# A change to a kernel

A Trainium2 kernel in raw Bass. Each change is traced through the code before it is run; then its result is given, and at the end why.

## The inputs

The reference program's inputs, by name, type and shape:

~~~text
L0_attn_x: float32 [1, 2048, 128]
L0_attn_Wq: float32 [16, 128, 64]
L0_attn_Wk: float32 [16, 128, 64]
L0_attn_Wv: float32 [16, 128, 64]
L0_attn_Wp: float32 [1024, 128]
L0_attn_bp: float32 [128]
L0_attn_rel_table: float32 [33, 16]
L0_ffn_w_gate: float32 [352, 128]
L0_ffn_w_up: float32 [352, 128]
L0_ffn_w_down: float32 [128, 352]
~~~

## The kernel

This version passes the check below. Parts that the changes do not touch are left out, as marked.

~~~python
from contextlib import ExitStack
import concourse.bass as bass
from concourse import mybir
F32 = mybir.dt.float32
F16 = mybir.dt.float16
BF16 = mybir.dt.bfloat16
I32 = mybir.dt.int32
ALU = mybir.AluOpType
ACT = mybir.ActivationFunctionType
AX = mybir.AxisListType
RMAX = bass.bass_isa.ReduceOp.max
P = 128
T = 2048
C = 128
H = 16
D = 64
I = 352
BLOCK = 16
MAX_REL = 16
NT = T // P
NC4 = T // 512
NCH = T // 256
BAND = P + MAX_REL
VW = 2 * D + 2
BIG = 2.0 ** 100
MASK = -(2.0 ** 64)
LINE = 2 * P + MAX_REL
EPS = 1e-5
GROUPS = []
# ... lines 30 to 33 left out
NG = len(GROUPS)
LAST_GROUP = [max(g for g in range(NG) if GROUPS[g][0] == c) for c in range(NCH)]
def group_columns(g):
    _, tiles = GROUPS[g]
    return tiles[-1][1] + tiles[-1][2]
def band_regions(g):
    c, tiles = GROUPS[g]
    out = []
    for j, col, _ in tiles:
        if j == 2 * c:
            out.append((col, BAND, 0))
        if j == 2 * c + 1:
            out.append((col, P, 0))
        if j == 2 * c - 1:
            out.append((col, MAX_REL, P))
    return out
BANDED = [g for g in range(NG) if band_regions(g)]
def banded_through(g):
    return sum(1 for x in BANDED if x <= g)
def max_items(tiles):
    items = [([(i, 512 * n, 512, 0)], [4 * i + n]) for i in tiles for n in range((i + 1) // 4)]
    items += [([(i, 512 * ((i + 1) // 4), 384, 0)], [4 * i + (i + 1) // 4]) for i in tiles if i % 4 == 2]
    for keys in (256, 128):
        pair = [i for i in tiles if (i + 1) % 4 == keys // P]
        items.append(([(i, 512 * ((i + 1) // 4), keys, keys * n) for n, i in enumerate(pair)],
                      [4 * i + (i + 1) // 4 for i in pair]))
    return items
NM0 = len(max_items(range(NT // 2)))
MAX_ITEMS = max_items(range(NT // 2)) + max_items(range(NT // 2, NT))
NM = len(MAX_ITEMS)
assert NM % 2 == 0
HI_LAG, LO_LAG, LAG = 1, 2, 4
NR = 4
MAX_AT = 2
SPLIT_SLOT = 12
PEEL = 7
BANK_USES = {1: ("proj", 1, 3), 4: ("mb", 0, 2), 6: ("mb", 0, 3), 10: ("mb", 1, 0), 11: ("mb", 1, 1),
             14: ("proj", 2, 0), 18: ("proj", 2, 1), 19: ("proj", 2, 2)}
ODD_USES = {7: ("tr", 0, 0), 13: ("tr", 0, 1), 16: ("tr", 0, 2)}
EVEN_USES = {5: ("tr", -1, 3), 7: ("v", 2, 0), 9: ("v", 2, 1), 13: ("v", 2, 2), 16: ("v", 2, 3)}
FIRST_HEAD = {**BANK_USES, **EVEN_USES, 4: (None, 0, 0), 0: ("proj", 1, 0), 1: ("proj", 1, 1), 2: ("proj", 1, 2),
              3: ("proj", 1, 3), 5: ("mb", 0, 2), 6: ("mb", 0, 3)}
ITEM_COUNTS = [2, 1, 2, 1, 1, 2, 2, 2, 2, 3, 2, 2, 1, 2, 2, 2, 1, 2, 2, 2]
ITEMS_AT = [list(range(sum(ITEM_COUNTS[:k]), sum(ITEM_COUNTS[:k + 1]))) for k in range(NG)]
assert sum(ITEM_COUNTS) == NM
FIRST_COUNTS = [6, 5, 5, 5, 5] + [2] * 5 + [2, 2, 3, 2, 2, 2, 2, 3, 2, 2]
assert sum(FIRST_COUNTS[:5]) == NM - NM0 and sum(FIRST_COUNTS[5:]) == sum(ITEM_COUNTS[:NG - MAX_AT])
def slot_items(u, heads):
    h, s = divmod(u, NG)
    if h == 0:
        a = sum(FIRST_COUNTS[:s]) + NM0
        return [divmod(n, NM) for n in range(a, a + FIRST_COUNTS[s])]
    head = h if s < MAX_AT else h + 1
    return [(head, n) for n in ITEMS_AT[(s - MAX_AT) % NG]] if head < heads else []
LAST_FIRST_USE = ("mb", 0, 1)
def bank_use(u, heads=10 ** 9):
    h, s = divmod(u, NG)
    uses = FIRST_HEAD if h == 0 else {**BANK_USES, **(ODD_USES if h % 2 else EVEN_USES)}
    kind, dh, c = uses.get(s, (None, 0, 0))
    hh = h + dh
    if kind is None or hh < 0 or hh >= heads:
        return None
    return kind, hh, c
def use_before(u, heads):
    u -= 1
    while u >= 0 and not bank_use(u, heads):
        u -= 1
    return bank_use(u, heads) if u >= 0 else LAST_FIRST_USE
def layer_kernel(nc, x, wq, wk, wv, wp, bp, rel_table, w_gate, w_up, w_down, out):
    band_dram = nc.dram_tensor("band_scratch", (2, H, LINE), F32, kind="Internal").ap()
    with ExitStack() as ctx:
        def sb(name, shape, dt=F32):
            return ctx.enter_context(nc.sbuf_tensor(name, shape, dt))
        def pb(name, cols):
            return ctx.enter_context(nc.psum_tensor(name, [P, cols], F32))
        def sem(name):
            return ctx.enter_context(nc.semaphore(name))
        st = [pb("scoresT0", 1024), pb("scoresT1", 1024)]
        mx = pb("max_scores", 1024)
        ov = pb("out_acc", 512)
        misc = pb("misc", 512)
        xb = sb("x_tokens", [P, NT, C])
        xt = sb("x_channels", [P, T])
        vo = sb("v_then_out", [P, H, NT * VW // 2])
        v16 = vo[:].rearrange("p h n -> p (h n)").bitcast(F16).rearrange("p (n w) -> p n w", w=VW)
        bias_keys = sb("bias_keys", [P, H, BAND])
        bias_max = sb("bias_max", [P, H, BAND], BF16)
        wqk = [sb(f"wqk{p}", [P, P]) for p in range(2)]
        w_units = sb("w_units", [P, P])
        w_scaled = sb("w_scaled", [P, P])
        w16 = sb("w_parts", [P, 2, 2, P], F16)
        x16 = sb("x_parts", [P, 2, T], F16)
        vs = [sb(f"v_head{p}", [P, NT * VW], F16) for p in range(2)]
        t_hi = sb("qk_hi", [P, T], F16)
        t_lo = sb("qk_lo", [P, T], F16)
        ops = sb("score_operands", [P, 8, T], F16)
        ma = [ops[:, p, :] for p in (0, 1)]
        sa = [ops[:, 2 + p, :] for p in (0, 1)]
        mb = [ops[:, 4 + p, :] for p in (0, 1)]
        sc = [ops[:, 6 + p, :] for p in (0, 1)]
        pr = sb("probs", [P, NR, 1024])
        pp = sb("probs_parts", [P, 8, 1024], F16)
        ph = [pp[:, b, :] for b in range(4)]
        pl = [pp[:, 4 + b, :] for b in range(4)]
        on = sb("out_pair", [P, NT, P])
        mxp = sb("max_parts", [P, NT, 4])
        mxt = sb("max_tiles", [P, NT])
        m16 = sb("max16", [P, NT], F16)
        mx_top = sb("mx_top", [P, 1])
        rden = sb("rden", [P, 2])
        id32 = sb("id32", [P, P])
        id16 = sb("id16", [P, P], F16)
        idb = sb("idb", [P, P], BF16)
        table = sb("table", [P, H])
        pick = sb("pick", [P, 2 * MAX_REL])
        stat = sb("stat", [P, 9])
        big = sb("largest", [P, 9])
        k8 = sb("scales", [P, 22])
        wv16 = sb("wv_parts", [P, 2, H * D], F16)
        wraw, wgu = xt[:, 0:6 * C + I], xt[:, 6 * C + I:6 * C + 3 * I]
        late = 6 * C + 3 * I
# ... lines 155 to 187 left out
        v_bank = [st[0][:, 0:512], st[0][:, 512:1024], st[1][:, 0:512], st[1][:, 512:1024]]
        first_bank = [mx[:, 0:512], mx[:, 512:1024], ov[:, 0:512], misc[:, 0:512]]
        def ot(pair):
            v = vo[:].rearrange("p (q two) n -> p q (two n)", two=2)
            return v[:, bass.ds(pair, 1), 0:T].rearrange("p q n -> p (q n)")
# ... lines 193 to 205 left out
        w_mul, w_high, w_low = sem("w_mul"), sem("w_high"), sem("w_low")
        w_place = sem("w_place")
        w_units_ready, x_high, x_low = sem("w_units_ready"), sem("x_high"), sem("x_low")
        w_loaded = [sem("w_loaded0"), sem("w_loaded1")]
        v_loaded = [sem("v_loaded0"), sem("v_loaded1")]
        proj_ready, qk_hi, qk_lo = sem("proj_ready"), sem("qk_hi_done"), sem("qk_lo_done")
        shuf = [sem(f"shuffled{c}") for c in range(2)]
        mx_filled, mx_reduced, m16_ready = sem("mx_filled"), sem("mx_reduced"), sem("m16_ready")
        mxt_ready = sem("mxt_ready")
        mb_ready, mb_done = sem("mb_ready"), sem("mb_done")
        st_ready, exp_done, hi_done, lo_done = sem("st_ready"), sem("exp_done"), sem("hi_done"), sem("lo_done")
        pv_done, rden_ready, norm_done = sem("pv_done"), sem("rden_ready"), sem("norm_done")
        tr_ready, tr_done = sem("tr_ready"), sem("tr_done")
        out_sem = sem("out_sem")
        y_ps, y_sb, yt_ps, res_rd, var_rd, std_rd = (sem(n) for n in ("y_ps", "y_sb", "yt_ps", "res_rd", "var_rd", "std_rd"))
        hround, hround_pool, z_rd = sem("hround"), sem("hround_pool"), sem("z_rd")
        xq_rd, xqt_ps, xqt_rd, gu_ps, silu_rd, hid_rd, hscale_rd, ha_rd, hr_rd, hq_rd, hqt_ps, hqt_rd, z_ps, fin_rd = (
            sem(n) for n in ("xq_rd", "xqt_ps", "xqt_rd", "gu_ps", "silu_rd", "hid_rd", "hscale_rd", "ha_rd", "hr_rd",
                             "hq_rd", "hqt_ps", "hqt_rd", "z_ps", "fin_rd"))
        def at(i, h, per, k):
            return i * (2 * per) + (h * per + k)
        def held(eng, value):
            if not isinstance(value, int):
                eng.compute_val(value)
            return value
        def load_w(sp, i, h):
            p = h % 2
            for n, w in enumerate((wq, wk)):
                src = w[bass.ds(i * 2 + h, 1), :, :].rearrange("o c d -> (o c) d")
                sp.dma_start(wqk[p][:, D * n:D * n + D], src).then_inc(w_loaded[p], 16)
        def shuffle(sp, i, h, half):
            p = h % 2
            parts = held(sp, at(i, h, NC4, 2 * half + 2))
            free = held(sp, at(i, h - 1, NG, 0)) if h >= 2 else 0
            cols = slice(1024 * half, 1024 * half + 1024)
            sp.wait_ge(qk_lo, parts)
            if h >= 2:
                sp.wait_ge(st_ready, free)
            both = ops[0:D, 2 + p:8:4, cols]
            sp.dma_start(both, t_hi[D:P, cols].rearrange("p (o n) -> p o n", o=1).to_broadcast([D, 2, 1024]))\
                .then_inc(shuf[half], 16)
            for dst, src in ((ma[p][0:D], t_hi[0:D]), (ma[p][D:P], t_hi[0:D]), (sa[p][D:P], t_lo[D:P]),
                             (mb[p][0:D], t_lo[0:D])):
                sp.dma_start(dst[:, cols], src[:, cols]).then_inc(shuf[half], 16)
        def load_v(sp, i, h):
            p = h % 2
            sp.wait_ge(v_lo, NC4 * (i + h // 2 + 1))
            if h >= 2:
                sp.wait_ge(pv_done, at(i, h - 1, NG, 0))
            pair = v16[:, NT * (h - p):NT * (h - p) + 2 * NT, :].rearrange("p (t two) w -> p t two w", two=2)
            sp.dma_start(vs[p][:].rearrange("p (t w) -> p t w", w=VW), pair[:, :, p, :]).then_inc(v_loaded[p], 16)
        def fetch(sp, i, h, more=True):
            shuffle(sp, i, h, 0)
            if more:
                if h == 1:
                    sp.wait_ge(proj_ready, NC4)
                else:
                    sp.wait_ge(w_low, at(i, h - 1, 1, 0))
                load_w(sp, i, h + 1)
            shuffle(sp, i, h, 1)
            load_v(sp, i, h)
        def misc_free(pe, i, event):
            kind, h, c = event
            if kind == "proj":
                pe.wait_ge(qk_lo, at(i, h, NC4, c + 1))
            elif kind == "mb":
                pe.wait_ge(mb_done, at(i, h, NC4, c + 1))
            elif kind == "v":
                pe.wait_ge(v_lo, (i + h // 2) * NC4 + c + 1)
            else:
                pe.wait_ge(tr_done, i * NC4 + ((h - 1) // 2 * NC4 + c + 1))
        def project(pe, i, h, c):
            p = h % 2
            cols = slice(512 * c, 512 * c + 512)
            if h == 0:
                pe.wait_ge(w_loaded[0], 32)
                pe.matmul(first_bank[c], wqk[0][:], xt[:, cols], start=True, stop=True).then_inc(proj_ready, 1)
                return
            pe.wait_ge(w_low, at(i, h, 1, 0))
            for n, (a, b) in enumerate(((0, 0), (0, 1), (1, 0))):
                last = pe.matmul(misc[:, 0:512], w16[:, p, a, :], x16[:, b, cols], start=(n == 0), stop=(n == 2))
            last.then_inc(proj_ready, 1)
        def project_v(pe, i, h, c, bank=None):
            bank = misc[:, 0:512] if bank is None else bank
            q = i + h // 2
            for n in range(4):
                t = slice((4 * c + n) * P, (4 * c + n) * P + P)
                for k, (a, b) in enumerate(((0, 0), (0, 1), (1, 0))):
                    last = pe.matmul(bank[:, P * n:P * n + P], x16[:, a, t], wv16[:, b, P * q:P * q + P],
                                     start=(k == 0), stop=(k == 2))
            last.then_inc(v_ready, 1)
        def max_fill(pe, i, h, n):
            p = h % 2
            segs, _ = MAX_ITEMS[n]
            pe.wait_ge(shuf[0 if n < NM0 else 1], i * 160 + 80 * (h + 1))
            if h or n >= 2:
                pe.wait_ge(mx_reduced, at(i, h, NM, n - 1))
            bank = mx[:, 512 * (n % 2):512 * (n % 2) + 512]
            for t, key, keys, col in segs:
                end = (t + 1) * P
                own = key <= t * P < key + keys
                beside = not own and key <= t * P - MAX_REL < key + keys
                last = pe.matmul(bank[:, col:col + keys], ma[p][:, t * P:t * P + P], sa[p][:, key:key + keys],
                                 start=True, stop=not (own or beside))
                if own:
                    a = max(key, t * P - MAX_REL) if t else 0
                    b0 = a - (t * P - MAX_REL)
                    last = pe.matmul(bank[:, col + a - key:col + end - key], idb[:],
                                     bias_max[:, bass.ds(i * 2 + h, 1), b0:BAND].rearrange("p o n -> p (o n)"),
                                     start=False, stop=True)
                if beside:
                    a = t * P - MAX_REL
                    last = pe.matmul(bank[:, col + a - key:col + keys], idb[:],
                                     bias_max[:, bass.ds(i * 2 + h, 1), 0:MAX_REL].rearrange("p o n -> p (o n)"),
                                     start=False, stop=True)
            last.then_inc(mx_filled, 1)
        def spread_max(pe, i, h, c):
            pe.wait_ge(m16_ready, at(i, h, 2, c // 2 + 1))
            for n in range(4):
                t = 4 * c + n
                last = pe.matmul(misc[:, P * n:P * n + P], m16[:, t:t + 1].to_broadcast([P, P]), id16[:],
                                 start=True, stop=True)
            last.then_inc(mb_ready, 1)
        def scores(pe, i, h, g):
            p, b = h % 2, g % 2
            c, tiles = GROUPS[g]
            if h or g >= 2:
                pe.wait_ge(exp_done, at(i, h, NG, g - 1))
            pe.wait_ge(mb_done, at(i, h, NC4, c // 2 + 1))
            for j, col, w in tiles:
                q0 = 256 * c + 256 - w
                o = st[b][:, col:col + w]
                keys = slice(j * P, j * P + P)
                pe.matmul(o, sa[p][:, keys], ma[p][:, q0:q0 + w], start=True, stop=False)
                last = pe.matmul(o, sc[p][:, keys], mb[p][:, q0:q0 + w], start=False, stop=True)
            last.then_inc(st_ready, 1)
        def weigh(pe, i, h, g):
            p, b = h % 2, g % 4
            c, tiles = GROUPS[g]
            first = g == 0 or GROUPS[g - 1][0] != c
            if first:
                pe.wait_ge(v_loaded[p], i * 16 + (h // 2 + 1) * 16)
                if h or c:
                    pe.wait_ge(norm_done, at(i, h, NCH, c))
            pe.wait_ge(lo_done, at(i, h, NG, g + 1))
            start = first
            for j, col, w in tiles:
                v_hi1 = vs[p][:, j * VW:j * VW + D + 1]
                v_low = vs[p][:, j * VW + D + 1:j * VW + 2 * D + 1]
                for n in range(w // P):
                    a = n + 2 - w // P
                    o = ov[:, a * (D + 1):a * (D + 1) + D + 1]
                    end = j == 2 * c + a
                    pe.matmul(o, ph[b][:, col + P * n:col + P * n + P], v_hi1, start=start, stop=False,
                              skip_group_check=True)
                    start = False
                    pe.matmul(o, pl[b][:, col + P * n:col + P * n + P], v_hi1, start=False, stop=end,
                              skip_group_check=True)
                    last = pe.matmul(o[:, 0:D], ph[b][:, col + P * n:col + P * n + P], v_low, start=False, stop=end,
                                     skip_group_check=True)
            last.then_inc(pv_done, 1)
        def turn_out(pe, i, h, c):
            pe.wait_ge(norm_done, at(i, h, NCH, 2 * c + 2))
            for n in range(4):
                last = pe.transpose(misc[:, P * n:P * n + P], on[:, 4 * c + n, :], id32[:])
            last.then_inc(tr_ready, 1)
        def qk_high(act, i, h, c):
            act.wait_ge(proj_ready, at(i, h, NC4, c + 1))
            if h:
                act.wait_ge(shuf[c // 2], i * 160 + 80 * h)
            act.activation(t_hi[:, 512 * c:512 * c + 512], misc[:, 0:512] if h else first_bank[c], ACT.Copy,
                           scale=s_p if h else s_q).then_inc(qk_hi, 1)
        V_SCALE = 2.0 ** -15 / C
        def v_high(act, i, h, c, bank=None):
            bank = misc[:, 0:512] if bank is None else bank
            q = i + h // 2
            act.wait_ge(v_ready, NC4 * q + c + 1)
            n = 2 * (NT * q + 4 * c)
            act.activation(v16[:, n:n + 8, 0:D], bank.rearrange("p (n d) -> p n d", d=D), ACT.Copy, scale=V_SCALE).then_inc(v_hi, 1)
        def v_low(v, i, h, c, bank=None):
            bank = misc[:, 0:512] if bank is None else bank
            q = i + h // 2
            v.wait_ge(v_hi, NC4 * q + c + 1)
            n = 2 * (NT * q + 4 * c)
            v.scalar_tensor_tensor(v16[:, n:n + 8, D + 1:2 * D + 1], bank.rearrange("p (n d) -> p n d", d=D), V_SCALE,
                                   v16[:, n:n + 8, 0:D], ALU.mult, ALU.subtract).then_inc(v_lo, 1)
        def keep_max(v, i, h, c):
            v.wait_ge(mb_ready, at(i, h, NC4, c + 1))
            if h:
                v.wait_ge(st_ready, at(i, h - 1, NG, 1))
            v.tensor_copy(mb[h % 2][D:P, 512 * c:512 * c + 512], misc[D:P, 0:512]).then_inc(mb_done, 1)
        def keep_out(v, i, h, c):
            v.wait_ge(tr_ready, i * NC4 + ((h - 1) // 2 * NC4 + c + 1))
            v.tensor_copy(ot(i + (h - 1) // 2)[:, 512 * c:512 * c + 512], misc[:, 0:512]).then_inc(tr_done, 1)
        def add_bands(v, i, h, g):
            v.wait_ge(st_ready, at(i, h, NG, g + 1))
            bias = bias_keys[:, bass.ds(i * 2 + h, 1), :]
            own = [col for col, n, b0 in band_regions(g) if b0 == 0]
            beside = [col for col, n, b0 in band_regions(g) if b0 == P]
            for col in beside:
                s = st[g % 2][:, col:col + MAX_REL]
                last = v.tensor_tensor(s, s, bias[:, :, P:BAND].rearrange("p o n -> p (o n)"), ALU.add)
            if own:
                s = st[g % 2][:, own[0]:own[0] + 512].rearrange("p (o n) -> p o n", o=2)[:, :, 0:BAND]
                last = v.tensor_tensor(s, s, bias.to_broadcast([P, 2, BAND]), ALU.add)
            last.then_inc(band_done, 1)
        def exps(act, i, h, g):
            if g in BANDED:
                act.wait_ge(band_done, at(i, h, len(BANDED), banded_through(g)))
            else:
                act.wait_ge(st_ready, at(i, h, NG, g + 1))
            if h or g >= NR:
                act.wait_ge(lo_done, at(i, h, NG, g - NR + 1))
            n = group_columns(g)
            act.activation(pr[:, g % NR, 0:n], st[g % 2][:, 0:n], ACT.Exp, scale=exp_scale).then_inc(exp_done, 1)
        def prob_high(act, i, h, g):
            act.wait_ge(exp_done, at(i, h, NG, g + 1))
            if h or g >= 4:
                act.wait_ge(pv_done, at(i, h, NG, g - 3))
            n = group_columns(g)
            act.activation(ph[g % 4][:, 0:n], pr[:, g % NR, 0:n], ACT.Copy).then_inc(hi_done, 1)
# ... lines 427 to 440 left out
        def prob_low(pool, i, h, g):
            pool.wait_ge(hi_done, at(i, h, NG, g + 1))
            n = group_columns(g)
            pool.tensor_tensor(pl[g % 4][:, 0:n], pr[:, g % NR, 0:n], ph[g % 4][:, 0:n], ALU.subtract).then_inc(lo_done, 1)
        def qk_low(v, i, h, c):
            v.wait_ge(qk_hi, at(i, h, NC4, c + 1))
            cols = slice(512 * c, 512 * c + 512)
            v.scalar_tensor_tensor(t_lo[:, cols], misc[:, 0:512] if h else first_bank[c], s_p if h else s_q, t_hi[:, cols], ALU.mult, ALU.subtract)\
                .then_inc(qk_lo, 1)
        def max_reduce(v, i, h, n):
            segs, outs = MAX_ITEMS[n]
            v.wait_ge(mx_filled, at(i, h, NM, n + 1))
            keys, a = segs[0][2], 512 * (n % 2)
            flat = mxp[:].rearrange("p t n -> p (t n)")
            if len(segs) == 1:
                dst, src = flat[:, outs[0]:outs[0] + 1], mx[:, a:a + keys]
            else:
                dst = flat[:, outs[0]:outs[1] + 1:outs[1] - outs[0]]
                src = mx[:, a:a + 2 * keys].rearrange("p (s k) -> p s k", k=keys)
            v.tensor_reduce(dst, src, AX.X, ALU.max).then_inc(mx_reduced, 1)
        def max_combine(v, i, h, half):
            rows = slice(NT // 2 * half, NT // 2 * half + NT // 2)
            v.wait_ge(mx_reduced, at(i, h, NM, NM if half else NM0))
            v.tensor_reduce(mxt[:, rows], mxp[:, rows, :], AX.X, ALU.max).then_inc(mxt_ready, 1)
            v.wait_ge(mxt_ready, at(i, h, 2, half + 1))
            if h:
                v.wait_ge(mb_ready, at(i, h - 1, NC4, 2 * half + 2))
            v.tensor_scalar(m16[:, rows], mxt[:, rows], 2.0 ** -21, None, ALU.mult, ALU.max, accum_out=mx_top[:]).then_inc(m16_ready, 1)
        def normalise(v, i, h, c):
            v.wait_ge(pv_done, at(i, h, NG, LAST_GROUP[c] + 1))
            o = ov[:, 0:2 * (D + 1)].rearrange("p (a d) -> p a d", a=2)
            if h or c:
                v.wait_ge(norm_done, at(i, h, NCH, c))
            v.reciprocal(rden[:].rearrange("p (a o) -> p a o", o=1), o[:, :, D:D + 1]).then_inc(rden_ready, 1)
            v.wait_ge(rden_ready, at(i, h, NCH, c + 1))
            if h >= 2:
                v.wait_ge(tr_ready, i * NC4 + ((h - 2) // 2 * NC4 + c // 2 + 1))
            v.scalar_tensor_tensor(on[:, 2 * c:2 * c + 2, D * (h % 2):D * (h % 2) + D], o[:, :, 0:D], un_v,
                                   rden[:].rearrange("p (a o) -> p a o", o=1).to_broadcast([P, 2, D]),
                                   ALU.mult, ALU.mult).then_inc(norm_done, 1)
        def lagged(u, lag):
            return divmod(u - lag, NG)
        def slot(engine, eng, i, u, begin=0, end=10 ** 9):
# ... lines 484 to 486 left out
            old = lambda lag: begin <= u - lag < end
            use = bank_use(u, heads)
            items = slot_items(u, heads)
            if engine == "pe":
                if here:
                    scores(eng, i, h, s)
                for head, n in items[:1]:
                    max_fill(eng, i, head, n)
                if use:
                    misc_free(eng, i, use_before(u, heads))
                    {"proj": project, "mb": spread_max, "tr": turn_out, "v": project_v}[use[0]](eng, i, use[1], use[2])
                if old(LAG):
                    weigh(eng, i, *lagged(u, LAG))
                for head, n in items[1:]:
                    max_fill(eng, i, head, n)
            elif engine == "act":
                if here:
                    exps(eng, i, h, s)
                if use and use[0] in ("proj", "v"):
                    {"proj": qk_high, "v": v_high}[use[0]](eng, i, use[1], use[2])
                if old(HI_LAG):
                    prob_high(eng, i, *lagged(u, HI_LAG))
            elif engine == "pool":
                if old(LO_LAG):
                    prob_low(eng, i, *lagged(u, LO_LAG))
                if s == SPLIT_SLOT and h + 2 < heads:
                    split_w(eng, i, h + 2)
            elif engine == "dve":
# ... lines 515 to 518 left out
                if old(LAG) and (u - LAG) % NG in LAST_GROUP:
                    hh, g = lagged(u, LAG)
                    normalise(eng, i, hh, LAST_GROUP.index(g))
                for head, n in items[1:]:
                    max_reduce(eng, i, head, n)
                for head, n in items:
                    if n in (NM0 - 1, NM - 1):
                        max_combine(eng, i, head, n // (NM - 1))
                if use:
                    {"proj": qk_low, "mb": keep_max, "tr": keep_out, "v": v_low}[use[0]](eng, i, use[1], use[2])
        def beside_last_head(engine, eng, u):
            if engine == "dve" and NG + 1 <= u < NG + 21:
                part, step = divmod(u - NG - 1, 10)
                cols = slice(0, 6 * C) if part == 0 else slice(6 * C, 6 * C + I)
                if part == step == 0:
                    eng.wait_ge(t_in, 16 * 7)
                    eng.wait_ge(st_ready, (H - 1) * NG)
                else:
                    eng.wait_ge(wquant, 10 * part + step)
                fp4_step(eng, wraw[:, cols], wraw[:, cols], wa, wb, cols.stop - cols.start, step).then_inc(wquant, 1)
            first = 2 * NG - H // 2 + 1
            if engine == "pe" and first <= u <= 2 * NG:
                if u == first:
                    eng.wait_ge(tr_done, (H // 2 - 1) * NC4 + 1)
                    eng.wait_ge(mx_reduced, H * NM)
                attend(eng, 0, mx[:, 0:512], u - first, u - first + 1)
            if engine == "act" and u == 2 * NG + 1:
                keep_y(eng, 0, mx[:, 0:512])
            if engine == "pe" and 2 * NG + 2 <= u <= 2 * NG + 4:
                turn_weights(eng, u - 2 * NG - 2)
            if engine == "act" and 2 * NG + 2 <= u <= 2 * NG + 4:
                keep_weights(eng, u - 2 * NG - 2)
        def attend(pe, c, bank, first=0, end=H // 2):
            for k in range(first, end):
                last = pe.matmul(bank, wp_sb[:, k, :],
                                 vo[:].rearrange("p (a two) n -> p a (two n)", two=2)[:, k, 512 * c:512 * c + 512],
                                 start=(k == 0), stop=(k == H // 2 - 1))
            if end == H // 2:
                last.then_inc(y_ps, 1)
        def keep_y(act, c, bank):
            act.wait_ge(y_ps, c + 1)
            if c:
                act.wait_ge(yt_ps, c)
            act.activation(yt, bank, ACT.Copy).then_inc(y_sb, 1)
        WEIGHT_BANK = (512, 0, 512)
# ... lines 564 to 578 left out
        def keep_weights(act, n):
            act.wait_ge(wt_ready, n + 1)
            a = WEIGHT_BANK[n]
            if n < 2:
                act.activation(wgu[:, I * n:I * n + I], mx[:, a:a + I], ACT.Copy).then_inc(wt_done, 1)
            else:
                act.activation(wd[:, 0:2, :].rearrange("p k c -> p (k c)"), mx[:, a:a + 2 * C], ACT.Copy)
                act.activation(wd[0:I - 2 * P, 2, :], mx[0:I - 2 * P, a + 2 * C:a + 3 * C], ACT.Copy).then_inc(wt_done, 1)
        def steps(engine, eng):
            for u in range(H * NG + 6):
                slot(engine, eng, 0, u, begin=0, end=H * NG)
                if u >= (H - 2) * NG + PEEL:
                    beside_last_head(engine, eng, u - (H - 2) * NG)
        def fp4_step(v, src, dst, a, b, n, step):
            scales = amax[:, 0:n // BLOCK], qscale[:, 0:n // BLOCK], qinv[:, 0:n // BLOCK]
            if step < 4:
                return fp4_scale_step(v, src, *scales, n, step)
            if step == 4:
                return fp4_divide(v, src, a, scales[2], n)
            if step < 9:
                return fp4_round_step(v, a, b, n, step - 5)
            return fp4_multiply(v, a, dst, scales[1], n)
        def blocks(t, n):
            return t[:, 0:n].rearrange("p (b e) -> p b e", e=BLOCK)
        def wide(t, n):
            return t.rearrange("p (b o) -> p b o", o=1).to_broadcast([P, n // BLOCK, BLOCK])
        def fp4_scales(v, src, most, scale, inverse, n, link):
            for step in range(4):
                link(fp4_scale_step(v, src, most, scale, inverse, n, step))
        def fp4_scale_step(v, src, most, scale, inverse, n, step):
            if step == 0:
                return v.tensor_reduce(most, blocks(src, n), AX.X, ALU.max, apply_absolute_value=True)
            if step == 1:
                return v.tensor_scalar(scale, most, 1.0 / 6.0, 1e-12, ALU.mult, ALU.max)
            if step == 2:
                return v.reciprocal(most, scale)
            return v.tensor_scalar(inverse, most, 1.0 - 2.0 ** -22, None, ALU.mult)
        def fp4_divide(eng, src, a, inverse, n):
            return eng.tensor_tensor(blocks(a, n), blocks(src, n), wide(inverse, n), ALU.mult)
        def fp4_round(v, a, b, n, link):
            for step in range(4):
                link(fp4_round_step(v, a, b, n, step))
        def fp4_round_step(v, a, b, n, step):
            a, b = a[:, 0:n], b[:, 0:n]
            if step == 0:
                return v.tensor_scalar(b.bitcast(I32), a.bitcast(I32), 0x7F800000, None, ALU.bitwise_and)
            if step == 1:
                return v.tensor_scalar(b, b, 1.0, 1.5 * 2.0 ** 22, ALU.max, ALU.mult)
            return v.tensor_tensor(a, a, b, ALU.add if step == 2 else ALU.subtract)
        def fp4_multiply(eng, a, dst, scale, n):
            return eng.tensor_tensor(blocks(dst, n), blocks(a, n), wide(scale, n), ALU.mult)
        NH = 2 * I
        def tile_pair(t, k):
            return t[:, NH * k:NH * k + NH]
        def half_scale(t, k):
            return t[:, NH // BLOCK * k:NH // BLOCK * (k + 1)]
        STAT_SET, PICK_SET, IDS_SET, ROWS_SET, MAX_SET, V_SET = 2, 7, 12, 10, 13, 17
# ... lines 636 to 638 left out
        def _(sp):
# ... lines 640 to 647 left out
            sp.dma_start(wv_sb.rearrange("c (h d) -> c h d", h=H), wv.rearrange("h c d -> c h d")).then_inc(wv_in, 16)
            load_w(sp, 0, 1)
            sp.wait_ge(band_out, 16)
            for s, dst, done in ((1, bands_in.rearrange("p (h c) -> p h c", h=H), band_in), (0, keys_in_sb.rearrange("p (h c) -> p h c", h=H), keys_in)):
                line = bass.AP(tensor=band_dram.tensor, offset=s * H * LINE, ap=[[1, P], [LINE, H], [1, BAND]])
                sp.dma_start(dst, line).then_inc(done, 16)
            shuffle(sp, 0, 0, 0)
            shuffle(sp, 0, 0, 1)
            load_v(sp, 0, 0)
            fetch(sp, 0, 1)
            sp.wait_ge(w_place, 1)
            for n, w in enumerate((w_gate, w_up)):
                for t in range(3):
                    rows = min(P, I - P * t)
                    sp.dma_start(wraw[0:rows, C * (3 * n + t):C * (3 * n + t) + C], w[P * t:P * t + rows, :]).then_inc(t_in, 16)
            sp.dma_start(wraw[:, 6 * C:6 * C + I], w_down).then_inc(t_in, 16)
            for h in range(2, H):
                fetch(sp, 0, h, more=h + 1 < H)
            o = out[0].rearrange("(q t p) c -> q p t c", p=P, t=4)
            for c in range(NC4):
                sp.wait_ge(fin_rd, c + 1)
                sp.dma_start(o[c], res2.rearrange("p (t c) -> p t c", t=4)).then_inc(out_sem, 16)
            sp.wait_ge(out_sem, 16 * NC4)
        @block.gpsimd
        def _(pool):
            pool.memset(id32[:], 0.0).then_inc(consts, 1)
            pool.memset(stat[:], 0.0).then_inc(consts, 1)
            pool.memset(pick[:], 0.0).then_inc(consts, 1)
# ... lines 676 to 690 left out
            pool.tensor_copy(idb[:], id32[:]).then_inc(consts, 1)
            pool.tensor_copy(id16[:], id32[:]).then_inc(consts, 1)
            pool.memset(mxp[:], -BIG).then_inc(consts, 1)
            for p in range(2):
# ... lines 695 to 704 left out
            pool.wait_ge(small_in, 32)
            pool.tensor_tensor(xb[:], xb[:], bp_sb[:].rearrange("p (o c) -> p o c", o=1).to_broadcast([P, NT, C]),
                               ALU.add).then_inc(xbp_ready, 1)
            pool.wait_ge(proj_ready, NC4)
# ... lines 709 to 726 left out
        def _(act):
            act.dma_start(table[0:2 * MAX_REL + 1, :], rel_table).then_inc(table_in, 16)
            for c in range(NC4):
                act.wait_ge(xt_ready, c + 1)
                act.activation(xt[:, 512 * c:512 * c + 512], st[c % 2][:, 0:512], ACT.Copy).then_inc(xt_done, 1)
            act.dma_start(bp_sb[:], bp.rearrange("(o c) -> o c", o=1).to_broadcast([P, C])).then_inc(small_in, 16)
            act.dma_start(wp_sb[:], wp.rearrange("(q p) c -> p q c", p=P)).then_inc(small_in, 16)
            act.wait_ge(scales_ready, 1)
# ... lines 735 to 754 left out
            def root():
                roots[0] += 1
                act.wait_ge(var_rd, roots[0])
                act.activation(rstd[:], ve[:], ACT.Sqrt).then_inc(std_rd, 1)
            def silu(c, t):
                act.wait_ge(gu_ps, 4 * c + t + 1)
                if c:
                    act.wait_ge(ha_rd, 2 * c - 1 + t // 2)
                act.activation(hid[:, I * t:I * t + I], st[t % 2][:, 0:I], ACT.Silu).then_inc(silu_rd, 1)
            def keep_hid(c, k):
                act.wait_ge(hqt_ps, 2 * c + k + 1)
                if c and k == 0:
                    act.wait_ge(z_ps, c)
                for n in range(2):
                    act.activation(hqt[:, 512 * n + 256 * k:512 * n + 256 * k + 256], mx[:, 256 * n:256 * n + 256], ACT.Copy)
                act.activation(hqt[0:rest, 1024 + 256 * k:1024 + 256 * k + 256], mx[0:rest, 512:768], ACT.Copy)\
                    .then_inc(hqt_rd, 1)
            rest = I - 2 * P
            for c in range(NC4 + 2):
                if c < NC4:
# ... lines 775 to 777 left out
                    act.wait_ge(xqt_ps, c + 1)
                    act.activation(xqt, misc[:, 0:512], ACT.Copy).then_inc(xqt_rd, 1)
                if c >= 2:
                    root()
# ... lines 782 to 792 left out
        def _(pe):
            pe.wait_ge(consts, PICK_SET)
            pe.wait_ge(table_in, 16)
            pe.matmul(misc[0:H, 0:2 * MAX_REL], table[0:2 * MAX_REL + 1, :], pick[0:2 * MAX_REL + 1, :],
                      start=True, stop=True).then_inc(band_ps, 1)
            for c in range(NC4):
                pe.wait_ge(x_in[c], 16)
# ... lines 800 to 805 left out
            for c in range(NC4):
                pe.wait_ge(xt_done, c + 1)
                project(pe, 0, 0, c)
            pe.wait_ge(x_low, 1)
            pe.wait_ge(wv_low, 1)
            for c in range(NC4):
                project_v(pe, 0, 0, c, v_bank[c])
            pe.wait_ge(consts, IDS_SET)
            pe.wait_ge(bmax_ready, 1)
            pe.wait_ge(qk_lo, NC4)
            for n in range(NM0):
                max_fill(pe, 0, 0, n)
            for c in range(2):
                if c:
                    misc_free(pe, 0, ("mb", 0, c - 1))
                spread_max(pe, 0, 0, c)
            pe.wait_ge(v_lo, NC4)
            steps("pe", pe)
            pe.wait_ge(exp_done, H * NG)
            pe.wait_ge(tr_done, H // 2 * NC4)
            pe.wait_ge(norm_done, H * NCH)
            def turn_y(c):
                pe.wait_ge(y_sb, c + 1)
                if c:
                    pe.wait_ge(res_rd, c)
                    pe.wait_ge(xqt_rd, c)
                for n in range(4):
                    last = pe.transpose(misc[:, P * n:P * n + P], yt[:, P * n:P * n + P], id32[:])
                last.then_inc(yt_ps, 1)
            def gate_up(c, t):
                b = st[t % 2]
                if t == 0:
                    pe.wait_ge(y_sb, min(c + 2, NC4))
                if 4 * c + t >= 2:
                    pe.wait_ge(hid_rd, 4 * c + t - 1)
                pe.matmul(b[:, 0:I], xqt[:, P * t:P * t + P], wgu[:, 0:I], start=True, stop=True)
                pe.matmul(b[:, 512:512 + I], xqt[:, P * t:P * t + P], wgu[:, I:2 * I], start=True, stop=True)\
                    .then_inc(gu_ps, 1)
            def turn_hid(c, k):
                pe.wait_ge(hq_rd, 2 * c + k + 1)
                if k or c:
                    pe.wait_ge(hqt_rd, 2 * c + k)
                for n in range(3):
                    rows = min(P, I - P * n)
                    for t in range(2):
                        a = I * (2 * k + t) + P * n
                        last = pe.transpose(mx[0:rows, 256 * n + P * t:256 * n + P * t + P], hq[:, a:a + rows], id32[:])
                last.then_inc(hqt_ps, 1)
            turn_y(0)
            pe.wait_ge(wt_done, 3)
            for c in range(NC4 + 1):
# ... lines 857 to 860 left out
                if c < NC4:
                    pe.wait_ge(xq_rd, c + 1)
                    for n in range(4):
                        last = pe.transpose(misc[:, P * n:P * n + P], xq[:, P * n:P * n + P], id32[:])
                    last.then_inc(xqt_ps, 1)
                    pe.wait_ge(xqt_rd, c + 1)
# ... lines 867 to 887 left out
        def _(v):
            n_links = [0]
            def link(ins):
                n_links[0] += 1
                ins.then_inc(dve, 1)
                v.wait_ge(dve, n_links[0])
# ... lines 894 to 898 left out
            v.tensor_reduce(stat[0:2 * MAX_REL + 1, 7:8], table[0:2 * MAX_REL + 1, :], AX.X, ALU.max,
                            apply_absolute_value=True).then_inc(stat_ready, 1)
            for c in range(NC4):
                v.wait_ge(x_in[c], 16)
                v.tensor_reduce(stat[:, c:c + 1], xb[:, 4 * c:4 * c + 4, :].rearrange("p t c -> p (t c)"), AX.X, ALU.max,
                                apply_absolute_value=True).then_inc(stat_ready, 1)
            v.wait_ge(w_in, 32)
            v.tensor_reduce(stat[:, 5:6], wq_all, AX.X, ALU.max, apply_absolute_value=True).then_inc(stat_ready, 1)
            v.tensor_reduce(stat[:, 6:7], wk_all, AX.X, ALU.max, apply_absolute_value=True).then_inc(stat_ready, 1)
            v.wait_ge(wv_in, 16)
            v.tensor_reduce(stat[:, 8:9], wv_sb, AX.X, ALU.max, apply_absolute_value=True).then_inc(stat_ready, 1)
            v.wait_ge(big_ready, 1)
            floor, bound, inv = k8[:, 5:6], k8[:, 6:8], k8[:, 8:10]
            top_x, top_v = tops[:, 0:1], tops[:, 4:5]
            link(v.tensor_reduce(big[:, 4:5], big[:, 0:4], AX.X, ALU.max))
            link(v.tensor_scalar(tops, big[:, 4:9], 1e-30, None, ALU.max))
            link(v.tensor_scalar(floor, tops[:, 3:4], 2.0 / C, 1.0 / C, ALU.mult, ALU.max))
            link(v.scalar_tensor_tensor(bound, tops[:, 1:3], top_x, floor.to_broadcast([P, 2]), ALU.mult, ALU.max))
            link(v.reciprocal(inv, bound))
            link(v.tensor_scalar(s_q[0:D], inv[0:D, 0:1], 2.0 ** 15 / C, None, ALU.mult))
            link(v.tensor_scalar(s_q[D:P], inv[D:P, 1:2], 2.0 ** 15 / C, None, ALU.mult))
            v.sem_inc(scales_ready, 1)
            link(v.reciprocal(units, tops))
            link(v.tensor_scalar(units, units, 2.0 ** 15, None, ALU.mult))
            v.sem_inc(units_ready, 1)
            link(v.scalar_tensor_tensor(f_scale, inv[:, 0:1], D ** 0.5 * (2.0 ** 15 / C) ** 2, inv[:, 1:2],
# ... lines 925 to 929 left out
            for n in range(2):
                link(v.tensor_scalar(w_units[:, D * n:D * n + D], pick[:, 0:1].to_broadcast([P, D]), 0.0, units[:, n + 1:n + 2],
                                     ALU.mult, ALU.add))
                link(v.scalar_tensor_tensor(s_p[D * n:D * n + D], tops[D * n:D * n + D, n + 1:n + 2], 2.0 ** -30,
# ... lines 934 to 937 left out
            for c in range(NC4):
                qk_low(v, 0, 0, c)
            v.wait_ge(x_high, 1)
            v.scalar_tensor_tensor(x16[:, 1, :], xt[:], s_x, x16[:, 0, :], ALU.mult, ALU.subtract).then_inc(x_low, 1)
            v.wait_ge(wv_high, 1)
            v.scalar_tensor_tensor(wv16[:, 1, :], wv_sb, s_w, wv16[:, 0, :], ALU.mult, ALU.subtract).then_inc(wv_low, 1)
            v.wait_ge(consts, V_SET)
            for c in range(NC4):
                v_low(v, 0, 0, c, v_bank[c])
            for n in range(NM0):
                max_reduce(v, 0, 0, n)
            max_combine(v, 0, 0, 0)
            for c in range(2):
                keep_max(v, 0, 0, c)
            v.wait_ge(bkey_ready, 1)
            steps("dve", v)
            v.wait_ge(tr_done, H // 2 * NC4)
            v.wait_ge(pv_done, H * NG)
            norms = [0]
            def norm(src, dst):
                norms[0] += 1
                for t in range(4):
                    last = v.bn_stats(bn[:, t, :], src[:, C * t:C * t + C])
# ... lines 961 to 963 left out
                link(last)
                link(v.tensor_scalar(ve[:], mv[:, :, 1], EPS, None, ALU.add))
                v.reciprocal(ve[:], ve[:]).then_inc(var_rd, 1)
                v.wait_ge(std_rd, norms[0])
# ... lines 968 to 972 left out
            for c in range(NC4 + 2):
                if c > 2:
                    v.wait_ge(fin_rd, c - 2)
                if c < NC4:
                    x1 = xb[:, 4 * c:4 * c + 4, :].rearrange("p t c -> p (t c)")
                    v.wait_ge(yt_ps, c + 1)
                    v.tensor_tensor(res, misc[:, 0:512], x1, ALU.add).then_inc(res_rd, 1)
                    v.wait_ge(res_rd, c + 1)
                    link(norm(res, x1))
# ... lines 982 to 1014 left out
_INS = ['L0_attn_x', 'L0_attn_Wq', 'L0_attn_Wk', 'L0_attn_Wv', 'L0_attn_Wp', 'L0_attn_bp', 'L0_attn_rel_table',
        'L0_ffn_w_gate', 'L0_ffn_w_up', 'L0_ffn_w_down']
_OUTS = [((1, T, C), 'float32')]
def kernel(**inputs):
# ... lines 1019 to 1024 left out
    for name in _INS:
        a = _np.ascontiguousarray(inputs[name])
        arrays[f"in_{name}_dram"] = a
        args.append(nc.dram_tensor(f"in_{name}_dram", a.shape, _mybir.dt.from_np(a.dtype), kind="ExternalInput").ap())
    for i, (shape, dtype) in enumerate(_OUTS):
        dt = _mybir.dt.from_np(_np.dtype(dtype))
        args.append(nc.dram_tensor(f"out_{i}_dram", shape, dt, kind="ExternalOutput").ap())
# ... lines 1032 to 1036 left out
~~~

## The check

Each version is built for the chip and then run in the instruction-level simulator with its race detector on. The run must end, and the outputs must be finite and agree with the reference within bounds. A version can fail by a data race, a semaphore race, a deadlock, NaN or inf, wrong values, a read of memory that it has not written, or a refusal by the build. The simulator fills memory that was never written with NaN and refuses most reads of bytes that still belong to an earlier tile.

## Change 1, to the kernel above

~~~diff
--- before.py
+++ after.py
@@ -67,12 +67,11 @@
 MAX_AT = 2
 SPLIT_SLOT = 12
 PEEL = 7
-BANK_USES = {1: ("proj", 1, 3), 4: ("mb", 0, 2), 6: ("mb", 0, 3), 10: ("mb", 1, 0), 11: ("mb", 1, 1),
-             14: ("proj", 2, 0), 18: ("proj", 2, 1), 19: ("proj", 2, 2)}
+BANK_USES = {1: ("proj", 1, 3), 2: ("mt", 0, 1), 9: ("mt", 1, 0), 14: ("proj", 2, 0), 18: ("proj", 2, 1), 19: ("proj", 2, 2)}
 ODD_USES = {7: ("tr", 0, 0), 13: ("tr", 0, 1), 16: ("tr", 0, 2)}
 EVEN_USES = {5: ("tr", -1, 3), 7: ("v", 2, 0), 9: ("v", 2, 1), 13: ("v", 2, 2), 16: ("v", 2, 3)}
-FIRST_HEAD = {**BANK_USES, **EVEN_USES, 4: (None, 0, 0), 0: ("proj", 1, 0), 1: ("proj", 1, 1), 2: ("proj", 1, 2),
-              3: ("proj", 1, 3), 5: ("mb", 0, 2), 6: ("mb", 0, 3)}
+FIRST_HEAD = {**BANK_USES, **EVEN_USES, 0: ("proj", 1, 0), 1: ("proj", 1, 1), 2: ("proj", 1, 2),
+              3: ("proj", 1, 3), 5: ("mt", 0, 1)}
 ITEM_COUNTS = [2, 1, 2, 1, 1, 2, 2, 2, 2, 3, 2, 2, 1, 2, 2, 2, 1, 2, 2, 2]
 ITEMS_AT = [list(range(sum(ITEM_COUNTS[:k]), sum(ITEM_COUNTS[:k + 1]))) for k in range(NG)]
 assert sum(ITEM_COUNTS) == NM
@@ -85,7 +84,7 @@
         return [divmod(n, NM) for n in range(a, a + FIRST_COUNTS[s])]
     head = h if s < MAX_AT else h + 1
     return [(head, n) for n in ITEMS_AT[(s - MAX_AT) % NG]] if head < heads else []
-LAST_FIRST_USE = ("mb", 0, 1)
+LAST_FIRST_USE = ("mt", 0, 0)
 def bank_use(u, heads=10 ** 9):
     h, s = divmod(u, NG)
     uses = FIRST_HEAD if h == 0 else {**BANK_USES, **(ODD_USES if h % 2 else EVEN_USES)}
@@ -100,6 +99,7 @@
         u -= 1
     return bank_use(u, heads) if u >= 0 else LAST_FIRST_USE
 def layer_kernel(nc, x, wq, wk, wv, wp, bp, rel_table, w_gate, w_up, w_down, out):
+    max_dram = nc.dram_tensor("max_scratch", (2, T), F16, kind="Internal").ap()
     band_dram = nc.dram_tensor("band_scratch", (2, H, LINE), F32, kind="Internal").ap()
     with ExitStack() as ctx:
         def sb(name, shape, dt=F32):
@@ -139,6 +139,7 @@
         mxp = sb("max_parts", [P, NT, 4])
         mxt = sb("max_tiles", [P, NT])
         m16 = sb("max16", [P, NT], F16)
+        m_rows = sb("max_rows", [NT // 2, 2, P], F16)
         mx_top = sb("mx_top", [P, 1])
         rden = sb("rden", [P, 2])
         id32 = sb("id32", [P, P])
@@ -212,7 +213,8 @@
         shuf = [sem(f"shuffled{c}") for c in range(2)]
         mx_filled, mx_reduced, m16_ready = sem("mx_filled"), sem("mx_reduced"), sem("m16_ready")
         mxt_ready = sem("mxt_ready")
-        mb_ready, mb_done = sem("mb_ready"), sem("mb_done")
+        mt_ready, mt_done = sem("mt_ready"), sem("mt_done")
+        max_out, mb_done = ([sem(f"{n}{half}") for half in range(2)] for n in ("max_out", "mb_done"))
         st_ready, exp_done, hi_done, lo_done = sem("st_ready"), sem("exp_done"), sem("hi_done"), sem("lo_done")
         pv_done, rden_ready, norm_done = sem("pv_done"), sem("rden_ready"), sem("norm_done")
         tr_ready, tr_done = sem("tr_ready"), sem("tr_done")
@@ -247,6 +249,16 @@
             for dst, src in ((ma[p][0:D], t_hi[0:D]), (ma[p][D:P], t_hi[0:D]), (sa[p][D:P], t_lo[D:P]),
                              (mb[p][0:D], t_lo[0:D])):
                 sp.dma_start(dst[:, cols], src[:, cols]).then_inc(shuf[half], 16)
+        def write_max(sp, i, h, half):
+            sp.wait_ge(mt_done, at(i, h, 2, half + 1))
+            row = max_dram[h % 2, 1024 * half:1024 * half + 1024].rearrange("(t p) -> t p", p=P)
+            sp.dma_start(row, m_rows[:, half, :]).then_inc(max_out[half], 16)
+        def spread_max(sp, i, h, half):
+            sp.wait_ge(max_out[half], 16 * (2 * i + h + 1))
+            if h:
+                sp.wait_ge(st_ready, at(i, h - 1, NG, 1))
+            row = max_dram[h % 2:h % 2 + 1, 1024 * half:1024 * half + 1024]
+            sp.dma_start(mb[h % 2][D:P, 1024 * half:1024 * half + 1024], row.to_broadcast([D, 1024])).then_inc(mb_done[half], 16)
         def load_v(sp, i, h):
             p = h % 2
             sp.wait_ge(v_lo, NC4 * (i + h // 2 + 1))
@@ -256,6 +268,8 @@
             sp.dma_start(vs[p][:].rearrange("p (t w) -> p t w", w=VW), pair[:, :, p, :]).then_inc(v_loaded[p], 16)
         def fetch(sp, i, h, more=True):
             shuffle(sp, i, h, 0)
+            write_max(sp, i, h - 1, 1)
+            spread_max(sp, i, h - 1, 1)
             if more:
                 if h == 1:
                     sp.wait_ge(proj_ready, NC4)
@@ -264,12 +278,14 @@
                 load_w(sp, i, h + 1)
             shuffle(sp, i, h, 1)
             load_v(sp, i, h)
+            write_max(sp, i, h, 0)
+            spread_max(sp, i, h, 0)
         def misc_free(pe, i, event):
             kind, h, c = event
             if kind == "proj":
                 pe.wait_ge(qk_lo, at(i, h, NC4, c + 1))
-            elif kind == "mb":
-                pe.wait_ge(mb_done, at(i, h, NC4, c + 1))
+            elif kind == "mt":
+                pe.wait_ge(mt_done, at(i, h, 2, c + 1))
             elif kind == "v":
                 pe.wait_ge(v_lo, (i + h // 2) * NC4 + c + 1)
             else:
@@ -319,19 +335,16 @@
                                      bias_max[:, bass.ds(i * 2 + h, 1), 0:MAX_REL].rearrange("p o n -> p (o n)"),
                                      start=False, stop=True)
             last.then_inc(mx_filled, 1)
-        def spread_max(pe, i, h, c):
-            pe.wait_ge(m16_ready, at(i, h, 2, c // 2 + 1))
-            for n in range(4):
-                t = 4 * c + n
-                last = pe.matmul(misc[:, P * n:P * n + P], m16[:, t:t + 1].to_broadcast([P, P]), id16[:],
-                                 start=True, stop=True)
-            last.then_inc(mb_ready, 1)
+        def turn_max(pe, i, h, half):
+            pe.wait_ge(m16_ready, at(i, h, 2, half + 1))
+            pe.matmul(misc[0:NT // 2, 0:P], m16[:, NT // 2 * half:NT // 2 * half + NT // 2], id16[:],
+                      start=True, stop=True).then_inc(mt_ready, 1)
         def scores(pe, i, h, g):
             p, b = h % 2, g % 2
             c, tiles = GROUPS[g]
             if h or g >= 2:
                 pe.wait_ge(exp_done, at(i, h, NG, g - 1))
-            pe.wait_ge(mb_done, at(i, h, NC4, c // 2 + 1))
+            pe.wait_ge(mb_done[c // 4], 16 * (2 * i + h + 1))
             for j, col, w in tiles:
                 q0 = 256 * c + 256 - w
                 o = st[b][:, col:col + w]
@@ -389,11 +402,11 @@
             n = 2 * (NT * q + 4 * c)
             v.scalar_tensor_tensor(v16[:, n:n + 8, D + 1:2 * D + 1], bank.rearrange("p (n d) -> p n d", d=D), V_SCALE,
                                    v16[:, n:n + 8, 0:D], ALU.mult, ALU.subtract).then_inc(v_lo, 1)
-        def keep_max(v, i, h, c):
-            v.wait_ge(mb_ready, at(i, h, NC4, c + 1))
+        def keep_max(v, i, h, half):
+            v.wait_ge(mt_ready, at(i, h, 2, half + 1))
             if h:
-                v.wait_ge(st_ready, at(i, h - 1, NG, 1))
-            v.tensor_copy(mb[h % 2][D:P, 512 * c:512 * c + 512], misc[D:P, 0:512]).then_inc(mb_done, 1)
+                v.wait_ge(max_out[half], 16 * (2 * i + h))
+            v.tensor_copy(m_rows[:, half, :], misc[0:NT // 2, 0:P]).then_inc(mt_done, 1)
         def keep_out(v, i, h, c):
             v.wait_ge(tr_ready, i * NC4 + ((h - 1) // 2 * NC4 + c + 1))
             v.tensor_copy(ot(i + (h - 1) // 2)[:, 512 * c:512 * c + 512], misc[:, 0:512]).then_inc(tr_done, 1)
@@ -464,7 +477,7 @@
             v.tensor_reduce(mxt[:, rows], mxp[:, rows, :], AX.X, ALU.max).then_inc(mxt_ready, 1)
             v.wait_ge(mxt_ready, at(i, h, 2, half + 1))
             if h:
-                v.wait_ge(mb_ready, at(i, h - 1, NC4, 2 * half + 2))
+                v.wait_ge(mt_ready, at(i, h - 1, 2, half + 1))
             v.tensor_scalar(m16[:, rows], mxt[:, rows], 2.0 ** -21, None, ALU.mult, ALU.max, accum_out=mx_top[:]).then_inc(m16_ready, 1)
         def normalise(v, i, h, c):
             v.wait_ge(pv_done, at(i, h, NG, LAST_GROUP[c] + 1))
@@ -494,7 +507,7 @@
                     max_fill(eng, i, head, n)
                 if use:
                     misc_free(eng, i, use_before(u, heads))
-                    {"proj": project, "mb": spread_max, "tr": turn_out, "v": project_v}[use[0]](eng, i, use[1], use[2])
+                    {"proj": project, "mt": turn_max, "tr": turn_out, "v": project_v}[use[0]](eng, i, use[1], use[2])
                 if old(LAG):
                     weigh(eng, i, *lagged(u, LAG))
                 for head, n in items[1:]:
@@ -525,7 +538,7 @@
                     if n in (NM0 - 1, NM - 1):
                         max_combine(eng, i, head, n // (NM - 1))
                 if use:
-                    {"proj": qk_low, "mb": keep_max, "tr": keep_out, "v": v_low}[use[0]](eng, i, use[1], use[2])
+                    {"proj": qk_low, "mt": keep_max, "tr": keep_out, "v": v_low}[use[0]](eng, i, use[1], use[2])
         def beside_last_head(engine, eng, u):
             if engine == "dve" and NG + 1 <= u < NG + 21:
                 part, step = divmod(u - NG - 1, 10)
@@ -654,6 +667,8 @@
             shuffle(sp, 0, 0, 0)
             shuffle(sp, 0, 0, 1)
             load_v(sp, 0, 0)
+            write_max(sp, 0, 0, 0)
+            spread_max(sp, 0, 0, 0)
             fetch(sp, 0, 1)
             sp.wait_ge(w_place, 1)
             for n, w in enumerate((w_gate, w_up)):
@@ -663,6 +678,8 @@
             sp.dma_start(wraw[:, 6 * C:6 * C + I], w_down).then_inc(t_in, 16)
             for h in range(2, H):
                 fetch(sp, 0, h, more=h + 1 < H)
+            write_max(sp, 0, H - 1, 1)
+            spread_max(sp, 0, H - 1, 1)
             o = out[0].rearrange("(q t p) c -> q p t c", p=P, t=4)
             for c in range(NC4):
                 sp.wait_ge(fin_rd, c + 1)
@@ -815,10 +832,7 @@
             pe.wait_ge(qk_lo, NC4)
             for n in range(NM0):
                 max_fill(pe, 0, 0, n)
-            for c in range(2):
-                if c:
-                    misc_free(pe, 0, ("mb", 0, c - 1))
-                spread_max(pe, 0, 0, c)
+            turn_max(pe, 0, 0, 0)
             pe.wait_ge(v_lo, NC4)
             steps("pe", pe)
             pe.wait_ge(exp_done, H * NG)
@@ -947,8 +961,7 @@
             for n in range(NM0):
                 max_reduce(v, 0, 0, n)
             max_combine(v, 0, 0, 0)
-            for c in range(2):
-                keep_max(v, 0, 0, c)
+            keep_max(v, 0, 0, 0)
             v.wait_ge(bkey_ready, 1)
             steps("dve", v)
             v.wait_ge(tr_done, H // 2 * NC4)
~~~

### Trace

1. Hunks in diff order.
- Schedule tables: `BANK_USES` loses the "mb" entries at 4, 6, 10, 11 and gains `2: ("mt", 0, 1)` and `9: ("mt", 1, 0)`. `FIRST_HEAD` drops the `4: (None, 0, 0)` entry and gets `5: ("mt", 0, 1)`. `EVEN_USES` and `ODD_USES` are context.
- `LAST_FIRST_USE` becomes `("mt", 0, 0)`.
- New DRAM scratch `max_dram` (2, T) F16; new SBUF `m_rows` [8, 2, 128] F16, 512 bytes per partition.
- Semaphores: `mt_ready`, `mt_done`, `max_out[2]`, `mb_done[2]` replace `mb_ready`, `mb_done`.
- SP: new `write_max` and `spread_max`, placed in `fetch`, in the prologue and after the last fetch.
- `misc_free`: an "mt" branch on `mt_done`.
- PE: `turn_max`, one matmul into `misc[0:8, 0:128]`, replaces four broadcast matmuls. `scores` waits on `mb_done[c // 4]`.
- DVE: `keep_max` copies to `m_rows`; `max_combine` waits on `mt_ready`.
- Dispatch dictionaries and both prologues follow.

2. Transpose arithmetic. `pe.matmul(misc[0:NT // 2, 0:P], m16[:, ...8 columns], id16[:], start=True, stop=True)` has stationary [128, 8] and moving [128, 128], so row t of the output holds `m16[:, t]` laid out along the columns. The copy to `m_rows[:, half, :]` is fp32 PSUM to F16 SBUF on DVE, which may read PSUM. `row` as `(t p) -> t p` with 8 tiles of 128 is 1024 elements. The read back repeats one source row over 64 partitions, and a source may repeat. Values and shapes match the old `mb[D:P]` contents.

3. Does `m_rows` get overwritten while a DMA still reads it? `keep_max(h, half)` waits `max_out[half]` ≥ 16h. For h=1, half 1 that is 16, the completion of `write_max(0, 1)`. Each half has its own semaphore and its own columns. That wait closes it.

4. Can two DMAs in flight mix on `mb_done[1]`? `spread_max(h+1, 1)` is issued after `mt_done` ≥ 2(h+1)+2. That needs `turn_max(h+1, 1)` at slot 2 of head h+1, behind all scores of head h on PE, which waited `mb_done[1]` ≥ 16(h+1). So the earlier transfer is complete. For half 0, `spread_max(h+1, 0)` waits `st_ready` ≥ 20h+1, whose `scores(h, 0)` waited `mb_done[0]` ≥ 16(h+1). On `max_out`, SP itself waits for each write before going on. No semaphore mixing.

5. DRAM read after write: `spread_max` waits `max_out[half]` ≥ 16(h+1), the full count. The Trainium skill's DMA page asks for exactly that completion wait between dependent DMAs. Reuse of row h%2 two heads later is behind scores of head h-2 through PE, `mt_done` and SP.

6. Head 0 walk. NG = 20, as `ITEM_COUNTS` has 20 entries. The prologue runs `turn_max(0,0)` (`mt_ready` = 1), `keep_max` (`mt_done` = 1), `write_max(0,0)` waiting 1, `spread_max(0,0)` giving `mb_done[0]` = 16. Scores with c < 4 need 16: satisfied.
In the steps, slots 0 to 3 project head 1. Max items of head 0's second half take `FIRST_COUNTS[:5]`, so `m16` half 1 is combined on DVE at slot 4. Slot 5 runs `turn_max(0,1)`, giving `mt_done` = 2. SP in `fetch(1)` waits for qk_lo 6, then `mt_done` ≥ 2, then spreads, giving `mb_done[1]` = 16. Scores with c ≥ 4 need that. Whether any such group falls before slot 5 depends on `GROUPS`, whose construction is left out; it is not relied on here.

7. When does `turn_max(1,0)` run? Its entry is `9: ("mt", 1, 0)` in `BANK_USES`. But the head-0 table is `{**BANK_USES, **EVEN_USES, ...}`, and `EVEN_USES` still reads `7: ("v", 2, 0), 9: ("v", 2, 1)`. A later mapping overrides an earlier one, so key 9 is `("v", 2, 1)`. The explicit keys of `FIRST_HEAD` are 0, 1, 2, 3, 5, so nothing restores 9. Is `("mt", 1, 0)` present at another slot? Head 0's keys are 0-3 proj, 5 mt(0,1), 7 v, 9 v, 13 v, 14 proj, 16 v, 18 proj, 19 proj. It is not. The old entries sat at 10 and 11, which `EVEN_USES` does not use.
The same collision recurs for every later even head through `{**BANK_USES, **(ODD_USES if h % 2 else EVEN_USES)}`, so an odd head's half 0 is never turned (head 15's included: at head 14, `("v", 2, 1)` gives hh = 16 and `bank_use` returns None). Odd heads use `ODD_USES` keys 7, 13, 16, with no clash at 9.

8. Do the other engines see the same table? PE and DVE both take `use = bank_use(u, heads)` and dispatch on `use[0]`, so `keep_max(1,0)` vanishes with `turn_max(1,0)`. `bank_use` itself has no assertion, and lookup of `("v", 2, 1)` is legal. The left-out lines of `slot` precede this choice, but the lookup itself is printed. The build gets no wrong shape from it.

9. Following the consequence. After head 0, `mt_ready` = `mt_done` = 2. SP at the end of `fetch(1)` reaches `write_max(sp, 0, 1, 0)`: `sp.wait_ge(mt_done, at(0, 1, 2, 1))` = 3. The next increment of `mt_done` would come from `keep_max(1, 1)` at u = 22, fed by `turn_max(1, 1)` on PE at u = 22.
PE at u = 20 first runs `scores(1, 0)`: group 0 has c = 0 (the code treats g = 0 as the first chunk), so it waits `mb_done[0]` ≥ 16·2 = 32. Only `spread_max(1, 0)` on SP raises it from 16, and SP stands at `mt_done` ≥ 3. PE stands at u = 20 and cannot reach u = 22; DVE cannot copy without `mt_ready` = 4. The cycle SP → DVE → PE → SP has no way out.

10. Could something else break in head 0 before that? `misc_free` with `use_before` stays consistent: after slot 7 `("v", 2, 0)` comes `("v", 2, 1)`, whose `v_lo` wait is that of the event before. `max_combine(1, 0)` waits `mt_ready` ≥ 1 and `max_combine(1, 1)` waits ≥ 2, both met. `load_v(1)` waits `v_lo` 4, met by the prologue. Shuffles of head 1 wait qk_lo 6 and 8, supplied by slots 0 to 3. Space grows by 512 bytes per partition, and semaphores by two on net. Nothing in the printed lines gives a race or a refusal earlier.

11. Weighing: the new DRAM path is well ordered, yet `turn_max` for head 1 half 0 is never emitted. The stop at `scores(1, 0)` occurs on every schedule, before any output is written. The forecast is a hang, with SP waiting for `mt_done` 3 and PE for `mb_done[0]` 32.

Verdict before the run: it deadlocks (chance of passing: 3 in 100).

### Result

The version deadlocked.

~~~text
DeadlockException: Deadlock detected!
simulate(): machine quiescent with 33 timeline(s) still parked — deadlock:
  core 0 I-108: parked on SemWait { wait: SyncWait { sync_type: semaphore, id: 157, ant_name: Some("mt_done"), wait_mode: sem_ge_imm, wait_value: Some(3), wait_reg: None }, receive_overhead_ns: 0 }
  core 0 I-1586: parked on SemWait { wait: SyncWait { sync_type: semaphore, id: 123, ant_name: Some("band_done"), wait_mode: sem_ge_imm, wait_value: Some(12), wait_reg: None }, receive_overhead_ns: 4 }
  core 0 I-17466: parked on SemWait { wait: SyncWait { sync_type: semaphore, id: 162, ant_name: Some("st_ready"), wait_mode: sem_ge_imm, wait_value: Some(21), wait_reg: None }, receive_overhead_ns: 7 }
[cut]
~~~

## Trying a fix

Steps 7 and 9 found it: SP's `mt_done` wait for 3 is `write_max(1, 0)`. DVE's `st_ready` 21 is `add_bands(1, 0)`, behind unscored `scores(1, 0)`; `band_done` 12 is likely ACT's `exps(1, 0)`. PE's line is cut. `("mt", 1, 0)` needs an unshadowed slot.

~~~diff
--- before.py
+++ after.py
@@ -68,5 +68,5 @@
 SPLIT_SLOT = 12
 PEEL = 7
-BANK_USES = {1: ("proj", 1, 3), 2: ("mt", 0, 1), 9: ("mt", 1, 0), 14: ("proj", 2, 0), 18: ("proj", 2, 1), 19: ("proj", 2, 2)}
+BANK_USES = {1: ("proj", 1, 3), 2: ("mt", 0, 1), 10: ("mt", 1, 0), 14: ("proj", 2, 0), 18: ("proj", 2, 1), 19: ("proj", 2, 2)}
 ODD_USES = {7: ("tr", 0, 0), 13: ("tr", 0, 1), 16: ("tr", 0, 2)}
 EVEN_USES = {5: ("tr", -1, 3), 7: ("v", 2, 0), 9: ("v", 2, 1), 13: ("v", 2, 2), 16: ("v", 2, 3)}
~~~

Slot 10 is free in every table. Head 0's slot 9 would also be too early: PE fills item (1, 9) only after the bank's use, whereas by slot 10 `max_combine(1, 0)` is reachable. Later heads combine half 0 at slot 8. `mt_done` then climbs 3, 4, 5 in SP's order, and `shuffle(1, 1)` precedes the wait. The remaining risk is a race in the DRAM path that the deadlock hid, or an order in the left-out `GROUPS`. Chance of passing: 88 in 100.

The patched version passed the check.

The run confirms that the schedule builds, ends and agrees with the reference within bounds; the patched version was not run on a chip. The patch cures the fault by restoring the missing turn, adds no wait and keeps the whole DRAM path. It gives up only the earlier slot 9 in odd heads, where that entry was not shadowed. No other place needs mending. That `band_done` 12 belongs to `exps(1, 0)` was a guess, as it rests on the left-out `GROUPS`. That slot 9 is too early in head 0 comes from the code; no run tested it.

## Why change 1 failed

The deciding rule is the code's dictionary merge order: where two mappings share a key, the one merged later wins, and the lookup reports nothing. Before the change the next head's half-0 maxima sat at keys that the even-head table leaves free, after the last half-0 item even in head 0. The semaphore cycle is in the program, so a chip would hang too (not run).

The trace in hindsight. Step 7 decided the case, and step 9 carried it to the waits in the message. Step 10 is false in "semaphores by two on net": two names go and six semaphores come, a net of four. The deadlock's DVE wait, already in head 1, settles that nothing stopped the run in head 0, including the question left open in step 6 about groups with c ≥ 4 before slot 5. The trace did not see that slot 9 would also be too early in head 0; slot 10 in the patched version avoids that.

To carry over. When an entry moves in a schedule table built by merging dictionaries, check its new key against the mappings merged after it, which would replace it, and those merged before it, whose entry it would replace. Check also that nothing its input needs is issued after it on the same engine.
